# A change to a kernel

A Trainium2 kernel in raw Bass. Each change is traced through the code before it is run; then its result is given, and at the end why.

## The inputs

From the reference program:

~~~python
kernel_name = 'mk_metaformer_d1_conv_nchw1024_d4a4d3'
~~~

The reference program's inputs, by name, type and shape:

~~~text
x: float32 [1, 1024, 64, 64]
L0_conv_log_A: float32 [64]
L0_conv_dt_w: float32 [1, 64]
L0_conv_dt_b: float32 [1]
L0_conv_ln_w: float32 [64, 64]
L0_conv_ln_b: float32 [64, 64]
L0_ffn_in_proj_w: float32 [4096, 1024]
L0_ffn_conv1d_w: float32 [2048, 1, 4]
L0_ffn_conv1d_bias: float32 [2048]
L0_ffn_x_proj_w: float32 [96, 2048]
L0_ffn_dt_proj_w: float32 [2048, 64]
L0_ffn_dt_proj_bias: float32 [2048]
L0_ffn_A_log: float32 [2048, 16]
L0_ffn_D: float32 [2048]
L0_ffn_conv1d_b_w: float32 [2048, 1, 4]
L0_ffn_conv1d_b_bias: float32 [2048]
L0_ffn_x_proj_b_w: float32 [96, 2048]
L0_ffn_dt_proj_b_w: float32 [2048, 64]
L0_ffn_dt_proj_b_bias: float32 [2048]
L0_ffn_A_b_log: float32 [2048, 16]
L0_ffn_D_b: float32 [2048]
L0_ffn_out_proj_w: float32 [1024, 2048]
~~~

## The kernel

This version passes the check below. Parts that the changes do not touch are left out, as marked.

~~~python
from contextlib import ExitStack
import concourse.bass as bass
from concourse import mybir
F32 = mybir.dt.float32
ALU = mybir.AluOpType
ACT = mybir.ActivationFunctionType
P = 128
C = 1024
HW = 4096
ROW = 64
NT = HW // P
KT = C // P
DI = 2048
DB = DI // P
NS = 16
R = 64
XO = R + 2 * NS
T = 512
NCH = HW // T
TB = T // P
TAPS = 4
HALO = TAPS - 1
G = 4
# ... lines 24 to 37 stand in the diff
    eng.wait_ge(sem, value)
    eng.sem_inc(passed, 1)
class Scope:
    def __init__(self, nc, stage):
        self.nc, self.stage, self.stack, self.sems = nc, stage, ExitStack(), []
    def __enter__(self):
# ... lines 44 to 50 left out
    def sb(self, name, shape):
        return self.stack.enter_context(self.nc.sbuf_tensor(f"{self.stage}_{name}", shape, F32))
# ... lines 53 to 59 left out
def stage_channel_norm(nc, passed, xn, ident, mean_w, mean_ps, x_d):
    NX = 3
    FULL, LEFT = NT // NX, NT % NX
    with Scope(nc, "n1") as sc:
        xin = sc.sb("xin", [P, NX, KT, P])
        zero = sc.sb("zero", [P, 512])
# ... lines 66 to 77 left out
        def _(pool):
            nc.gpsimd.memset(ident[:], 0.0).then_inc(const_ready, 1)
            pool.wait_ge(const_ready, 1)
            nc.gpsimd.affine_select(out=ident[:], in_=ident[:], compare_op=ALU.not_equal, fill=1.0, base=0,
                                    pattern=[[-1, P]], channel_multiplier=1).then_inc(const_ready, 1)
            nc.gpsimd.memset(mean_w[:], 1.0 / HW).then_inc(const_ready, 1)
            nc.gpsimd.memset(zero[:], 0.0).then_inc(const_ready, 1)
        @block.sync
        def _(sp):
# ... lines 87 to 91 left out
            with sp.Fori(0, FULL - 1) as j:
# ... lines 93 to 97 left out
        def _(pe):
# ... lines 99 to 101 left out
            def transpose(j, i):
                pe.wait_ge(x_loaded[i], (j + 1) * LOAD)
                pe.wait_ge(normalised, j * NX + i + 1)
                for k in range(KT):
                    last = nc.tensor.matmul(xt[:, i, k * P:(k + 1) * P], xin[:, i, k], ident[:], is_transpose=True,
                                            start=(k % 4 == 0), stop=(k % 4 == 3))
                last.then_inc(transposed, 1)
# ... lines 109 to 124 left out
        def _(dve):
            def statistics(j, i):
                dve.wait_ge(transposed, j * NX + i + 1)
                for h in range(2):
                    last = nc.vector.bn_stats(stats[:, i, h], xt[:, i, h * 512:(h + 1) * 512])
                last.then_inc(chain, 1)
# ... lines 131 to 133 left out
                nc.vector.tensor_scalar(mv[:, i, 1:2], mv[:, i, 1:2], EPS_C, None, ALU.add).then_inc(var_ready, 1)
            def normalise(j, i):
# ... lines 136 to 138 left out
                nc.vector.tensor_scalar(xn[:, ds(j * (NX * C) + i * C, C)], xt[:, i], mv[:, i, 0:1],
                                        rstd[:, i:i + 1], ALU.subtract, ALU.mult).then_inc(normalised, 1)
# ... lines 141 to 160 left out
def stage_pixel_variance(nc, xn, mean_w, mean_ps, rstd2):
    with Scope(nc, "n2") as sc:
        sq = sc.sb("sq", [P, 2, C])
        zero = sc.sb("zero", [P, 512])
# ... lines 165 to 169 left out
        def _(pool):
            nc.gpsimd.memset(zero[:], 0.0).then_inc(zero_ready, 1)
# ... lines 172 to 191 left out
        def _(pe):
# ... lines 193 to 196 left out
            with pe.Fori(0, NT // 2) as j:
                for s in range(2):
                    pe.wait_ge(squared, j * 2 + s + 1)
                    for h in range(2):
                        last = nc.tensor.matmul(var_ps[:, h * 512:(h + 1) * 512], mean_w[:],
                                                sq[:, s, h * 512:(h + 1) * 512], start=False, stop=False)
                    last.then_inc(summed, 1)
            for h in range(2):
                last = nc.tensor.matmul(var_ps[:, h * 512:(h + 1) * 512], zero[:, 0:P], zero[:], start=False, stop=True)
            last.then_inc(var_done, 1)
def stage_channel_scan(nc, passed, xn, ident, rstd2, mv, x_d, lnw_d, lnb_d, dtw_d, dtb_d, loga_d):
    with Scope(nc, "n3") as sc:
# ... lines 209 to 213 left out
        decay = sc.sb("decay", [P, 2, C])
        scanned = sc.sb("scanned", [P, 2, C])
        stats, mv_t = sc.sb("stats", [P, 2, 2, 6]), sc.sb("mv_t", [P, 2, 2])
        dt_ps = sc.ps("dt_ps", [P, 2, C])
        xt = sc.ps("xt", [P, 2, C])
        par_loaded, x_loaded = sc.sem("par_loaded"), [sc.sem("x_loaded0"), sc.sem("x_loaded1")]
        scaled, normed, dt_done = sc.sem("scaled"), sc.sem("normed"), sc.sem("dt_done")
        ab_done, log_done, relu_done = sc.sem("ab_done"), sc.sem("log_done"), sc.sem("relu_done")
        sp_done, decay_done, scan_done = sc.sem("sp_done"), sc.sem("decay_done"), sc.sem("scan_done")
        transposed, added, chain = sc.sem("transposed"), sc.sem("added"), sc.sem("chain")
        achain, setup = sc.sem("achain"), sc.sem("setup")
# ... lines 225 to 237 left out
        def _(pool):
            def scale(j):
# ... lines 240 to 255 left out
        def _(dve):
# ... lines 257 to 270 left out
            def scan(j):
# ... lines 272 to 281 left out
                for s in range(2):
                    hold(dve, added, j * 2 + s + 3, passed)
                    for h in range(2):
                        last = nc.vector.bn_stats(stats[:, s, h], xn[:, ds(j * (2 * C) + s * C + h * 512, 512)])
# ... lines 286 to 298 left out
        def _(act):
            def affine(j):
                for s in range(2):
                    act.wait_ge(scaled, j * 2 + s + 1)
                    nc.scalar.activation(xn[:, ds(j * (2 * C) + s * C, C)], xn[:, ds(j * (2 * C) + s * C, C)],
                                         ACT.Identity, bias=lnb[:, ds(j * 2 + s, 1)],
                                         scale=lnw[:, ds(j * 2 + s, 1)]).then_inc(normed, 1)
            def step(j, after=True):
# ... lines 307 to 317 left out
                for s in range(2):
                    act.wait_ge(sp_done, j * 2 + s + 1)
                    act.wait_ge(scan_done, j * 2 + s + 1)
                    nc.scalar.activation(decay[:, s], sp_[:, s], ACT.Exp,
                                         scale=aneg[:, ds(j * 2 + s, 1)]).then_inc(decay_done, 1)
            nc.scalar.preload_act_table_set("natural_log_exp_and_others")
            act.wait_ge(par_loaded, 5 * LOAD)
            affine(0)
            nc.scalar.activation(aneg[:], aneg[:], ACT.Exp).then_inc(achain, 1)
# ... lines 327 to 330 left out
            act.sem_inc(scan_done, 2)
# ... lines 332 to 335 left out
        def _(pe):
            def dt_rows(j, ahead):
                for s in range(2):
# ... lines 339 to 341 left out
                    for h in range(2):
                        last = nc.tensor.matmul(dt_ps[:, s, h * 512:(h + 1) * 512], row_w[:],
                                                xn[:, ds(j * (2 * C) + s * C + h * 512, 512)], start=True, stop=True)
                    last.then_inc(dt_done, 1)
            def transpose(j):
                for s in range(2):
                    pe.wait_ge(x_loaded[s], (j + 1) * LOAD)
                    pe.wait_ge(added, j * 2 + s + 1)
                    for k in range(KT):
                        last = nc.tensor.matmul(xt[:, s, k * P:(k + 1) * P], xin[:, s, k], ident[:], is_transpose=True,
                                                start=(k % 4 == 0), stop=(k % 4 == 3))
                    last.then_inc(transposed, 1)
            pe.wait_ge(setup, 4)
# ... lines 355 to 359 left out
def stage_token_norm(nc, xn, ident, mv, hnT_d, x1T_d, x_pad_d):
    with Scope(nc, "n4") as sc:
# ... lines 362 to 364 left out
        zero = sc.sb("zero", [P, DB * NS])
# ... lines 366 to 377 left out
        def _(pool):
            nc.gpsimd.memset(zero[:], 0.0).then_inc(zero_ready, 1)
# ... lines 380 to 384 left out
        def _(dve):
            dve.sem_inc(x_copied, 2)
            nc.vector.tensor_scalar(rstd[:], mv3[:, :, 1], EPS_T, None, ALU.add).then_inc(chain, 1)
# ... lines 388 to 390 left out
            nc.vector.scalar_tensor_tensor(nmr[:], mv3[:, :, 0], -1.0, rstd[:], ALU.mult,
                                           ALU.mult).then_inc(stats_ready, 1)
# ... lines 393 to 398 left out
        def _(act):
# ... lines 400 to 402 left out
            with act.Fori(0, NT // 2) as j:
                for s in range(2):
                    act.wait_ge(stats_ready, 1)
                    act.wait_ge(hn_t, j * 2 + s + 1)
                    nc.scalar.activation(hn[:, s], xn[:, ds(j * (2 * C) + s * C, C)], ACT.Identity,
                                         bias=nmr[:, ds(j * 2 + s, 1)],
                                         scale=rstd[:, ds(j * 2 + s, 1)]).then_inc(normed, 1)
                for s in range(2):
                    act.wait_ge(hn_t, j * 2 + s + 3)
                    act.wait_ge(hn_stored[s], (j + 1) * LOAD)
                    nc.scalar.activation(hn_out[:, s], hn_ps[:, s], ACT.Copy).then_inc(hn_copied, 1)
        @block.tensor
        def _(pe):
            pe.sem_inc(hn_t, 2)
            pe.sem_inc(x_t, 2)
            with pe.Fori(0, NT // 2) as j:
                for s in range(2):
                    pe.wait_ge(x_moved, j * 2 + s + 1)
                    pe.wait_ge(x_copied, j * 2 + s + 1)
                    for k in range(KT):
                        last = nc.tensor.matmul(x_ps[:, s, k * P:(k + 1) * P], xs[:, s, k * P:(k + 1) * P], ident[:],
                                                is_transpose=True, start=(k % 4 == 0), stop=(k % 4 == 3))
                    last.then_inc(x_t, 1)
                    pe.wait_ge(normed, j * 2 + s + 1)
                    pe.wait_ge(hn_copied, j * 2 + s + 1)
                    for k in range(KT):
                        last = nc.tensor.matmul(hn_ps[:, s, k * P:(k + 1) * P], hn[:, s, k * P:(k + 1) * P], ident[:],
                                                is_transpose=True, start=(k % 4 == 0), stop=(k % 4 == 3))
                    last.then_inc(hn_t, 1)
        @block.sync
        def _(sp):
# ... lines 434 to 437 left out
            for side in (0, HALO + HW):
                sp.dma_start(x_pad_d[:, side:side + HALO].rearrange("(b p) t -> p b t", p=P),
                             zero[:, 0:DB * HALO].rearrange("p (b t) -> p b t", t=HALO)).then_inc(zero_stored, LOAD)
            with sp.Fori(0, NT // 2) as j:
# ... lines 442 to 452 left out
def stage_scan(nc, ident, hnT_d, winx_d, winz_d, wx_d, wdt_d, convp_d, par_d, skip_d,
               x_pad_d, xc_d, z_d, bc_d, yT_d):
    with Scope(nc, "scan") as sc:
        hn = sc.sb("hn", [P, KT, T])
        win = sc.sb("win", [P, 2, KT, P])
        diag = sc.sb("diag", [P, 2, TAPS, P])
        wx = sc.sb("wx", [P, 2, XO])
# ... lines 460 to 466 stand in the diff
        convp = sc.sb("convp", [P, 2 * DB, TAPS + 1])
        prm = sc.sb("prm", [P, 2 * DB, NPAR])
# ... lines 469 to 480 stand in the diff
        yT = sc.ps("yT", [P, TB, P])
# ... lines 482 to 490 stand in the diff
        HALF = NCH * DB
        NU = 2 * HALF
        NA = 2
        NPL = 2
        SCR = 4 * NW - 3
        def back(i):
            return i % NU < HALF
        def direction(i):
            return 1 if back(i) else 0
        def block_of(i):
            return (0 if back(i) else DB) + i % DB
        def t0(chunk):
# ... lines 503 to 512 stand in the diff
        def decay(b, n):
            return prm[:, block_of(b), n:n + 1]
        NORMAL = dict(into=(0, 2), diag=1, copy=7, conv=5, xc=10, proj=11)
        EARLY = dict(into=(0, 2), diag=1, copy=5, conv=5, xc=8, proj=8)
        LATER = dict(into=(8, 10), diag=6, copy=11, conv=11, xc=12, proj=13)
        def inputs_of(b):
            if b == 0:
                return [(DB, EARLY), (DB + 1, LATER)]
            return [(b + DB + 1, NORMAL)] if b + DB + 1 < NU else []
        def in_steps_of(b):
            if not back(b):
# ... lines 524 to 529 stand in the diff
        def stored_to(b):
            return (2 * DB + sum(stores_of(i) for i in range(b + 1))) * LOAD
        block = sc.block()
        @block.sync
        def _(sp):
            def load_win(i):
                src = winx_d if back(i) else winz_d
                sp.dma_start(win[:, i % 2], src[i % DB]).then_inc(win_in[i % 2], LOAD)
            def load_hn(chunk):
                sp.dma_start(hn[:], hnT_d.rearrange("(k p) t -> p k t", p=P)[:, :, ds(t0(chunk), T)]
                             ).then_inc(S["hn_loaded"], LOAD)
            def load_a(a):
                s, db, t = a % 2, a % DB, t0(a // DB)
                if back(a):
# ... lines 544 to 547 left out
                sp.dma_start(wx[:, s], wx_d[direction(a)][db]).then_inc(a_in[s], LOAD)
            def load_p(b):
                sp.dma_start(wdt[:, b % 2], wdt_d[direction(b)][b % DB]).then_inc(p_in[b % 2], LOAD)
                sp.dma_start(xc[:, b % 2], xc_d[b % HALF]).then_inc(p_in[b % 2], LOAD)
            def store_bc(chunk):
                hold(sp, S["proj_copied"], chunk + 1, S["passed"])
                sp.dma_start(bc_d[chunk % NCH], proj[R:XO, :]).then_inc(S["bc_stored"], LOAD)
            def broadcast(chunk, c, g):
                b = chunk * DB - 1
                if chunk and c == 0:
                    hold(sp, S["w_done"], b * NS + g * G + G, S["passed"])
                elif chunk:
                    in_v, in_p = (sum(n < (g + 1) * G for n in ns) for ns in (VN, PN))
                    hold(sp, S["hc_done"], b * NV + in_v + 2, S["passed"])
                    hold(sp, S["hp_done"], b * NP + in_p + NP, S["passed"])
                dst, sem = ((bcast_b, b_loaded), (bcast_c, c_loaded))[c]
                k = chunk % NCH
                src = bc_d[k:k + 1, c * NS + g * G:c * NS + (g + 1) * G].rearrange("o n t -> (o n) t")
                sp.dma_start(dst[:, g * G:(g + 1) * G], src.partition_broadcast(P)).then_inc(sem[g], LOAD)
            def store_x(a):
                if back(a):
                    hold(sp, S["in_copied"], a + 3, S["passed"])
                    sp.dma_start(x_pad_d[ds(a % DB * P, P), ds(t0(a // DB) + HALO, T)],
                                 x[:, a % 2, 0:T]).then_inc(S["stored"], LOAD)
            def store_xc(a):
                hold(sp, S["xc_copied"], a + 3, S["passed"])
                sp.dma_start(xc_d[a % HALF], xc_out[:, a % 2]).then_inc(S["stored"], LOAD)
            def before_scan(a):
                store_x(a)
                store_xc(a)
                hold(sp, S["stored"], (a + 1) * 2 * LOAD, S["passed"])
                hold(sp, S["proj_mm"], a + 1, S["passed"])
# ... lines 580 to 592 left out
            def unit(b):
                chunk, at = b // DB, b % DB
# ... lines 595 to 604 left out
                sp.dma_start(yT_d[direction(b - 1)][(b - 1) % HALF + 1 if b else 0],
                             y_out[:, (b + 1) % 2]).then_inc(S["stored"], LOAD)
# ... lines 607 to 619 left out
                if at == DB - 1 and more:
                    broadcast(chunk + 1, 1, 0)
                    broadcast(chunk + 1, 0, 3)
                for a, _ in inputs_of(b):
                    store_xc(a)
                if at == DB - 1 and more:
                    broadcast(chunk + 1, 1, 1)
                if not back(b):
                    hold(sp, S["in_copied"], b + 3, S["passed"])
                    sp.dma_start(z_d[ds(at * P, P), ds(t0(chunk), T)], z_out[:, b % 2]).then_inc(S["stored"], LOAD)
                hold(sp, S["stored"], stored_to(b), S["passed"])
                for a, _ in inputs_of(b):
                    hold(sp, S["proj_mm"], a + 1, S["passed"])
                    if a + 2 < NU:
                        if back(a + 2):
                            load_win(a + 2)
                        load_a(a + 2)
                if HALF <= b + 2 < NU:
                    load_win(b + 2)
            for d in range(2):
                i = (1 - d) * DB
                sp.dma_start(par[:, i:i + DB], par_d[d].rearrange("u p k -> p u k")).then_inc(S["par_loaded"], LOAD)
                sp.dma_start(convp[:, i:i + DB], convp_d[d].rearrange("u p k -> p u k")).then_inc(S["par_loaded"], LOAD)
# ... lines 643 to 646 left out
            for d in range(2):
                for db in range(DB):
                    i = (1 - d) * DB + db
                    sp.dma_start(skip[:, i:i + 1], skip_d[d][db]).then_inc(S["skip_loaded"], LOAD)
            for j in range(DB // 2):
                for a in (j * 2, j * 2 + 1):
                    if a + 2 < DB:
                        hold(sp, S["in_mm"], a + 1, S["passed"])
# ... lines 655 to 660 left out
            hold(sp, S["yT_copied"], NU + 1, S["passed"])
            sp.dma_start(yT_d[0][HALF], y_out[:, 1]).then_inc(S["stored"], LOAD)
            hold(sp, S["stored"], stored_to(NU - 1) + LOAD, S["passed"])
        @block.tensor
        def _(pe):
            def dt_matmul(b):
                pe.wait_ge(p_in[b % 2], (b // 2 + 1) * (NPL * LOAD))
                pe.wait_ge(S["proj_copied"], b // DB + 1)
                nc.tensor.matmul(dt_ps[:], wdt[:, b % 2], proj[0:R, :], start=True, stop=True).then_inc(S["dt_mm"], 1)
            def in_proj(s, i0, i1, bank=in_ps[:]):
                for i in range(i0, i1):
                    last = nc.tensor.matmul(bank, win[:, s, i], hn[:, i], start=(i == 0), stop=(i == KT - 1))
                if i1 == KT:
                    last.then_inc(S["in_mm"], 1)
            def convolution(s, rev, bank=dt_ps[:]):
                for i in range(TAPS):
                    at = HALO - i if rev else i
# ... lines 678 to 691 stand in the diff
                    pe.wait_ge(win_in[s], (j + 1) * LOAD)
                    pe.wait_ge(S["hn_loaded"], LOAD)
                    in_proj(s, 0, KT, bank=h[:, s])
                for s in range(2):
                    pe.wait_ge(S["xc_copied"], j * 2 + s + 1)
                    pe.wait_ge(S["diag_done"], j * (2 * TAPS) + s * TAPS + TAPS)
                    pe.wait_ge(S["in_copied"], j * 2 + s + 3)
                    convolution(s, True, bank=da[:, s])
# ... lines 700 to 711 stand in the diff
            def conv_step(a, b):
                pe.wait_ge(S["dt_read"], min(b + 2, NU))
                pe.wait_ge(S["xc_copied"], a + 2)
                pe.wait_ge(S["diag_done"], a * TAPS + TAPS)
                if back(a):
                    pe.wait_ge(S["in_copied"], a + 3)
                else:
                    pe.wait_ge(a_in[a % 2], (a // 2 + 1) * (NA * LOAD))
                convolution(a % 2, back(a))
# ... lines 721 to 732 stand in the diff
                    if n in POOL_AT:
                        i = POOL_AT.index(n)
                        pe.wait_ge(S["hp_done"], b * NP + i + 1 + NP)
                        for tb in range(TB):
                            last = nc.tensor.matmul(yT[:, tb], hp[:, i, tb * P:(tb + 1) * P], ident[:],
                                                    is_transpose=True, start=False, stop=False)
                        last.then_inc(S["hp_used"], 1)
                    early = b + 2 < NU and (b + 2) % DB
                    late = b == 0 or (b + 1) % DB == 0
                    if n == 0 and late and b + 1 < NU:
                        pe.wait_ge(S["dt_read"], b + 1)
                        if b:
                            pe.wait_ge(S["xc_copied"], min(b + DB + 1, NU) + 2)
                        dt_matmul(b + 1)
                    if n == DT_AT and early:
                        pe.wait_ge(S["dt_read"], b + 2)
                        pe.wait_ge(S["xc_copied"], min(b + DB + 2, NU) + 2)
# ... lines 750 to 761 stand in the diff
                            nc.tensor.matmul(yT[:, tb], ud[:, tb * P:(tb + 1) * P], ident[:],
                                             is_transpose=True, start=False, stop=False)
                    if n in VN:
                        i = VN.index(n)
                        pe.wait_ge(S["hc_done"], b * NV + i + 3)
# ... lines 767 to 784 stand in the diff
        @block.scalar
# ... lines 786 to 795 stand in the diff
            def delta_step(b):
                act.wait_ge(S["ln_done"], b + 1)
                if b:
                    act.wait_ge(S["du_done"], b)
                nc.scalar.activation(delta[:, b % 2], v[:], ACT.Identity, bias=decay(b, BIAS_HIGH)
                                     ).then_inc(S["delta_done"], 1)
            def in_copy(i):
                act.wait_ge(S["in_mm"], i + 1)
                out = x[:, i % 2, 0:T] if back(i) else z_out[:, i % 2]
                nc.scalar.activation(out, in_ps[:], ACT.Copy).then_inc(S["in_copied"], 1)
            def xc_copy(s, db, bank=dt_ps[:]):
                nc.scalar.activation(xc_out[:, s], bank, ACT.Identity,
# ... lines 808 to 814 stand in the diff
                nc.scalar.activation(proj[:], proj_ps[0:XO, :], ACT.Copy).then_inc(S["proj_copied"], 1)
            def yT_copy(b):
                if b >= 1:
# ... lines 818 to 823 stand in the diff
                                         scale=convp[:, ds(db, 1), i:i + 1].rearrange("p u k -> p (u k)")
                                         ).then_inc(S["diag_done"], 1)
            def save(b, n):
# ... lines 827 to 833 stand in the diff
                    act.wait_ge(a_in[s], (j + 1) * (NA * LOAD))
                    act.wait_ge(S["conv_mm"], j * 2 + s + 1)
                    diagonal(s, j * 2 + s)
                    act.wait_ge(S["in_mm"], j * 2 + s + 1)
                    nc.scalar.activation(x[:, s, 0:T], h[:, s], ACT.Copy).then_inc(S["in_copied"], 1)
                for s in range(2):
                    act.wait_ge(S["conv_mm"], j * 2 + s + 3)
                    xc_copy(s, j * 2 + s, da[:, s])
            def unit(b):
                s, nxt, ins = b % 2, b + 1 < NU, inputs_of(b)
                for n in range(NS):
                    save(b, n)
                    if n == 0:
                        act.wait_ge(S["delta_done"], b + 1)
                    nc.scalar.activation(da[:, n % 2], delta[:, s], ACT.Exp,
                                         scale=decay(b, n)).then_inc(S["exp_done"], 1)
                    if n == 0 and b % DB == DB - 1 and nxt:
                        proj_copy(b // DB + 1)
                    for a, when in ins:
                        if n == when["diag"]:
                            act.wait_ge(S["conv_mm"], a + 1)
                            diagonal(a % 2, block_of(a))
                    if n == 2:
                        yT_copy(b - 1)
# ... lines 858 to 864 stand in the diff
                            if back(i):
                                act.wait_ge(a_in[i % 2], (i // 2 + 1) * (NA * LOAD))
                            else:
                                act.wait_ge(S["stored"], stored_to(b - 2))
                            in_copy(i)
                    if nxt and n == (7 if late else 5):
                        ln_step(b + 1)
                    if nxt and n == (8 if late else 6):
                        delta_step(b + 1)
                    if n == 10:
                        act.wait_ge(S["skip_loaded"], 2 * DB * LOAD)
                        act.wait_ge(S["u_done"], b + 1)
                        act.wait_ge(S["yT_copied"], b + 1)
                        nc.scalar.activation(ud[:], u[:, s], ACT.Copy,
                                             scale=skip[:, block_of(b):block_of(b) + 1]).then_inc(S["ud_done"], 1)
                    for a, when in ins:
                        if n == when["xc"]:
# ... lines 882 to 907 stand in the diff
            for b in range(NU):
                unit(b)
# ... lines 910 to 918 stand in the diff
                hold(pool, S["ud_done"], b + 1, S["passed"])
                nc.gpsimd.tensor_scalar(u[:, s], xc[:, s], 10.0, -10.0, ALU.min, ALU.max).then_inc(S["u_done"], 1)
                pool.wait_ge(S["u_done"], b + 1)
                pool.wait_ge(S["delta_done"], b + 1)
                nc.gpsimd.tensor_tensor(du[:, s], delta[:, s], u[:, s], ALU.mult).then_inc(S["du_done"], 1)
            def weigh_b(b, g, single=False):
                s = b % 2
                pool.wait_ge(S["du_done"], b + 1)
                pool.wait_ge(b_loaded[g], (b // DB + 1) * LOAD)
                pool.wait_ge(S["scan_done"], b * NS + (g * G + G - NW * G + SCR))
                if single:
                    for i in range(G):
                        nc.gpsimd.tensor_tensor(w[:, g, i], du[:, s], bcast_b[:, g * G + i],
                                                ALU.mult).then_inc(S["w_done"], 1)
                else:
                    nc.gpsimd.tensor_tensor(w[:, g], du[:, s].unsqueeze(1).to_broadcast([P, G, T]),
                                            bcast_b[:, g * G:(g + 1) * G], ALU.mult).then_inc(S["w_done"], G)
            def weigh_c(b, i):
                n = PN[i]
# ... lines 938 to 964 stand in the diff
            for b in range(NU):
                unit(b)
        @block.vector
        def _(dve):
            def scan(b, n):
# ... lines 970 to 980 stand in the diff
                dve.wait_ge(c_loaded[n // G], (b // DB + 1) * LOAD)
                dve.wait_ge(S["scan_done"], b * NS + n + 1 + SCR)
# ... lines 983 to 1005 stand in the diff
                unit(b)
def stage_out(nc, passed, ident, yf_d, yb_d, z_d, wout_d, x1T_d, out_d):
    with Scope(nc, "out") as sc:
        wout = sc.sb("wout", [P, KT, DB, P])
        yg = sc.sb("yg", [P, 2, DB, T])
# ... lines 1011 to 1015 left out
        zero, one, minus = sc.sb("zero", [P, T]), sc.sb("one", [P, T]), sc.sb("minus", [P, T])
# ... lines 1017 to 1028 left out
        def chunks(eng, prepare, project, ahead=0):
            def step(c, g, q):
# ... lines 1031 to 1033 left out
                elif not (isinstance(c, int) and c + 2 == NCH):
                    prepare(c + 2, g, q2 - KT)
                project(c, g, q)
# ... lines 1037 to 1040 left out
            with eng.Fori(0, NCH // 2 - 1) as i:
# ... lines 1042 to 1046 left out
            for q in range(KT):
                project(NCH - 1, 1, q)
        @block.sync
        def _(sp):
            sp.sem_inc(o_stored[0], LOAD)
            sp.sem_inc(o_stored[1], LOAD)
            def prepare(c, g, q):
                for s in range(2):
                    db, i = 2 * q + s, slot(q, s)
                    hold(sp, gated, c * DB + db + 1, passed)
# ... lines 1057 to 1064 left out
            def project(c, g, q):
                s = q % 2
                hold(sp, o_done, c * KT + q + 1, passed)
                sp.dma_start(x1[:, s], x1T_d[q * P:(q + 1) * P, ds(c * T, T)]).then_inc(x_loaded[s], LOAD)
                hold(sp, o_done, c * KT + q + 3, passed)
                sp.dma_start(out_d[q * P:(q + 1) * P, ds(c * T, T)], o[:, s]).then_inc(o_stored[s], LOAD)
# ... lines 1071 to 1074 left out
        def _(pool):
            nc.gpsimd.memset(zero[:], 0.0).then_inc(const_ready, 1)
            nc.gpsimd.memset(one[:], 1.0).then_inc(const_ready, 1)
            nc.gpsimd.memset(minus[:], -1.0).then_inc(const_ready, 1)
            def prepare(c, g, q):
                for s in range(2):
                    i = slot(q, s)
                    pool.wait_ge(y_loaded[i], y_loads(c, q))
                    nc.gpsimd.tensor_tensor(yf[:, i], yf[:, i], yb[:, i], ALU.add).then_inc(summed, 1)
# ... lines 1084 to 1093 left out
        def _(pe):
            def prepare(c, g, q):
                for s in range(2):
# ... lines 1097 to 1099 left out
                    for tb in range(TB):
                        last = nc.tensor.matmul(yt_ps[:, s, tb * P:(tb + 1) * P], yf[:, slot(q, s), tb * P:(tb + 1) * P],
                                                ident[:], is_transpose=True, start=(tb == 0), stop=(tb == TB - 1))
                    last.then_inc(yt_done, 1)
            def project(c, g, q):
                pe.wait_ge(w_loaded[q], LOAD)
                if q == 0:
                    pe.wait_ge(gated, c * DB + DB + NY)
                pe.wait_ge(o_read, c * KT + q + 1)
                for b in range(DB):
                    last = nc.tensor.matmul(o_ps[:, q % 2], wout[:, q, b], yg[:, g, b], start=(b == 0),
                                            stop=(b == DB - 1))
                last.then_inc(o_mm, 1)
            chunks(pe, prepare, project)
        @block.vector
        def _(dve):
# ... lines 1116 to 1119 left out
            def prepare(c, g, q):
                for s in range(2):
# ... lines 1122 to 1124 left out
                    nc.vector.tensor_tensor(yg[:, g, u], yt_ps[:, s], sz[:, slot(q, s)], ALU.mult).then_inc(gated, 1)
            def project(c, g, q):
                s = q % 2
                def after(step):
                    hold(dve, o_step, c * (KT * STEPS) + (q * STEPS + step), passed)
                dve.wait_ge(const_ready, 3)
                dve.wait_ge(o_mm, c * KT + q + 1)
                dve.wait_ge(o_stored[s], c * (KT // 2 * LOAD) + (q // 2 + 1) * LOAD)
                nc.vector.tensor_copy(o[:, s], o_ps[:, s]).then_inc(o_read, 1)
                dve.wait_ge(o_read, c * KT + q + 3)
                nc.vector.tensor_tensor(test[:, s], o[:, s], o[:, s], ALU.not_equal).then_inc(o_step, 1)
                after(1)
                nc.vector.copy_predicated(o[:, s], test[:, s].bitcast(u32), zero[:]).then_inc(o_step, 1)
                for step, (op, bound, value) in ((2, (ALU.is_gt, FMAX, one)), (4, (ALU.is_lt, -FMAX, minus))):
                    dve.wait_ge(o_step, c * (KT * STEPS) + (q * STEPS + step))
                    nc.vector.tensor_scalar(test[:, s], o[:, s], bound, None, op).then_inc(o_step, 1)
                    after(step + 1)
                    nc.vector.copy_predicated(o[:, s], test[:, s].bitcast(u32), value[:]).then_inc(o_step, 1)
                dve.wait_ge(o_step, c * (KT * STEPS) + (q * STEPS + STEPS))
                dve.wait_ge(x_loaded[s], c * (KT // 2 * LOAD) + (q // 2 + 1) * LOAD)
                nc.vector.tensor_tensor(o[:, s], o[:, s], x1[:, s], ALU.add).then_inc(o_done, 1)
            chunks(dve, prepare, project)
def metaformer(nc, x, dt_w, dt_b, log_a, ln_w, ln_b, winx, winz, wout, wx, wdt, convp, par, skip, out):
# ... lines 1148 to 1153 left out
    yT = [scratch(f"yT{d}", (NCH * DB + 1, P, TB, P)) for d in range(2)]
    with Scope(nc, "all") as top:
        ident = top.sb("ident", [P, P])
        passed = top.sem("passed")
# ... lines 1158 to 1206 left out
~~~

## The check

Each version is built for the chip and then run in the instruction-level simulator with its race detector on. The run must end, and the outputs must be finite and agree with the reference within bounds. A version can fail by a data race, a semaphore race, a deadlock, NaN or inf, wrong values, a read of memory that it has not written, or a refusal by the build. The simulator fills memory that was never written with NaN and refuses most reads of bytes that still belong to an earlier tile.

## Change 1, to the kernel above

~~~diff
--- before.py
+++ after.py
@@ -24,14 +24,18 @@
 NG = NS // G
 NOUT = 6
 PN = [2, 5, 8, 11]
-VN = [n for n in range(NS) if n not in PN]
-NV, NP = len(VN), len(PN)
+TN = [4, 10]
+SN = sorted(PN + TN)
+VN = [n for n in range(NS) if n not in SN]
+NV, NP, NTN, NSN = len(VN), len(PN), len(TN), len(SN)
+NHS = 4
 NW = 4
 EPS_C, EPS_HW, EPS_T = 1e-6, 1e-5, 1e-5
 FMAX = 3.4028234663852886e38
 LOAD = 16
-NPAR = NS + 4
-BIAS, BIAS_HIGH, BIAS_LOW, ONE = range(NS, NPAR)
+NPAR = NS + 5
+RAISED, UPPER, BIAS_HIGH, BIAS_LOW1, ONE = range(NS, NPAR)
+DT_MIN, DT_MAX = 1e-5, 1.0
 def ds(start, n):
     return bass.ds(start, n)
 def hold(eng, sem, value, passed):
@@ -460,7 +464,6 @@
         x = sc.sb("x", [P, 2, T + HALO])
         xc_out = sc.sb("xc_out", [P, 2, T])
         z_out = sc.sb("z_out", [P, 2, T])
-        zero = sc.sb("zero", [P, T])
         proj = sc.sb("proj", [XO, T])
         bcast_b, bcast_c = sc.sb("bcast_b", [P, NS, T]), sc.sb("bcast_c", [P, NS, T])
         par, skip = sc.sb("par", [P, 2 * DB, 1 + NS]), sc.sb("skip", [P, 2 * DB])
@@ -469,12 +472,13 @@
         wdt = sc.sb("wdt", [R, 2, P])
         xc = sc.sb("xc", [P, 2, T])
         state = sc.sb("state", [P, 2 * DB * NS])
-        v, dt = sc.sb("v", [P, T]), sc.sb("dt", [P, T])
+        v = sc.sb("v", [P, T])
         delta, u, du = (sc.sb(n, [P, 2, T]) for n in ("delta", "u", "du"))
         ud = sc.sb("ud", [P, T])
         w = sc.sb("w", [P, NW, G, T])
         hc = sc.sb("hc", [P, NOUT, T])
-        hs, hp = sc.sb("hs", [P, NP, T]), sc.sb("hp", [P, NP, T])
+        hs, hp = sc.sb("hs", [P, NHS, T]), sc.sb("hp", [P, NP, T])
+        c_diag, h_turned = sc.sb("c_diag", [P, NTN, TB, P]), sc.sb("h_turned", [P, T])
         y_out = sc.sb("y_out", [P, 2, TB, P])
         da = sc.ps("da", [P, 2, T])
         h = sc.ps("h", [P, 2, T])
@@ -482,9 +486,10 @@
         proj_ps = sc.ps("proj_ps", [P, T])
         dt_ps, in_ps = sc.ps("dt_ps", [P, T]), sc.ps("in_ps", [P, T])
         names = ("setup", "hn_loaded", "diag_done", "in_mm", "in_copied", "conv_mm", "xc_copied", "proj_mm",
-                 "proj_closed", "proj_copied", "bc_stored", "dt_mm", "dt_read", "v_done", "mag_done", "ln_done",
-                 "delta_done", "par_loaded", "skip_loaded", "prm_step", "u_done", "du_done", "ud_done", "exp_done", "w_done",
-                 "scan_done", "hc_done", "h_saved", "hc_used", "hp_done", "hp_used", "yT_copied", "stored", "passed")
+                 "proj_copied", "bc_stored", "dt_mm", "dt_read", "v_done", "mag_done", "ln_done",
+                 "delta_done", "par_loaded", "skip_loaded", "prm_step", "prm_shifted", "u_done", "du_done", "ud_done", "exp_done", "w_done",
+                 "scan_done", "hc_done", "h_saved", "hc_used", "hp_done", "hp_used", "yT_copied", "stored", "passed",
+                 "c_diag_done", "h_turn_mm", "h_turn_copied", "h_turned_used")
         S = {n: sc.sem(n) for n in names}
         b_loaded, c_loaded = [sc.sem(f"b_loaded{g}") for g in range(NG)], [sc.sem(f"c_loaded{g}") for g in range(NG)]
         a_in, p_in, win_in = ([sc.sem(f"{n}{s}") for s in range(2)] for n in ("a_in", "p_in", "win_in"))
@@ -503,10 +508,14 @@
             return (NCH - 1 - chunk) * T if chunk < NCH else (chunk - NCH) * T
         def flip(b, ap):
             return ap[:, ::-1] if back(b) else ap
-        def h_slot(n):
-            if n in PN:
-                return hs[:, PN.index(n)]
-            return h[:, VN.index(n) % 2]
+        def h_slot(b, n):
+            if n in SN:
+                return hs[:, (b * NSN + SN.index(n)) % NHS]
+            return h[:, (b * NV + VN.index(n)) % 2]
+        def hc_slot(b, n):
+            return hc[:, (b * NV + VN.index(n)) % NOUT]
+        def in_copies(b):
+            return min(b + DB + 2, HALF) if back(b) else b + 1
         def state_of(b, n):
             i = block_of(b) * NS + n
             return state[:, i:i + 1]
@@ -524,6 +533,10 @@
                 return [(b, NORMAL)]
             return [(a, when) for a, when in inputs_of(b) if back(a)]
         POOL_AT = [5, 8, 11, 14]
+        def turn_steps(b):
+            if b == 0:
+                return dict(mm=(12, 14), copy=(NS - 1, NS - 1), add=(14, NS - 1))
+            return dict(mm=(8, 12), copy=(12, NS - 1), add=(12, NS - 1))
         SKIP, DT_AT = 11, 13
         def stores_of(b):
             return 1 + sum(2 if back(a) else 1 for a, _ in inputs_of(b)) + (0 if back(b) else 1)
@@ -678,14 +691,25 @@
                     last = nc.tensor.matmul(bank, diag[:, s, i], x[:, s, at:at + T], start=(i == 0),
                                             stop=(i == TAPS - 1))
                 last.then_inc(S["conv_mm"], 1)
-            def project(s):
-                nc.tensor.matmul(proj_ps[0:XO, :], wx[:, s], xc_out[:, s], start=False,
-                                 stop=False).then_inc(S["proj_mm"], 1)
-            def open_projection():
-                nc.tensor.matmul(proj_ps[0:XO, :], zero[:, 0:XO], zero[:], start=True, stop=False)
-            def close_projection():
-                nc.tensor.matmul(proj_ps[0:XO, :], zero[:, 0:XO], zero[:], start=False,
-                                 stop=True).then_inc(S["proj_closed"], 1)
+            def project(a):
+                nc.tensor.matmul(proj_ps[0:XO, :], wx[:, a % 2], xc_out[:, a % 2], start=(a % DB == 0),
+                                 stop=(a % DB == DB - 1)).then_inc(S["proj_mm"], 1)
+            def turn(b, k):
+                pe.wait_ge(S["scan_done"], b * NS + TN[k] + 1 + SCR)
+                pe.wait_ge(S["in_copied"], in_copies(b) + 2)
+                if b * NTN + k:
+                    pe.wait_ge(S["h_turn_copied"], b * NTN + k)
+                for tb in range(TB):
+                    last = nc.tensor.matmul(in_ps[:, tb * P:(tb + 1) * P], h_slot(b, TN[k])[:, tb * P:(tb + 1) * P],
+                                            ident[:], is_transpose=True, start=(tb == 0), stop=(tb == TB - 1))
+                last.then_inc(S["h_turn_mm"], 1)
+            def add_turned(b, k):
+                pe.wait_ge(S["h_turn_copied"], b * NTN + k + 1)
+                pe.wait_ge(S["c_diag_done"], b // DB * NTN + k + 1)
+                for tb in range(TB):
+                    last = nc.tensor.matmul(yT[:, tb], c_diag[:, k, tb], h_turned[:, tb * P:(tb + 1) * P],
+                                            start=False, stop=False)
+                last.then_inc(S["h_turned_used"], 1)
             def before_scan(j):
                 for s in range(2):
                     pe.wait_ge(S["in_copied"], j * 2 + s + 1)
@@ -700,12 +724,14 @@
                 for s in range(2):
                     pe.wait_ge(S["xc_copied"], j * 2 + s + 3)
                     pe.wait_ge(a_in[s], (j + 1) * (NA * LOAD))
-                    project(s)
-            def in_step(i, half):
+                    project(j * 2 + s)
+            def in_step(i, half, b):
                 if half == 0:
                     pe.wait_ge(win_in[i % 2], (i // 2 + 1) * LOAD)
                     pe.wait_ge(S["hn_loaded"], (i // DB + 1) * LOAD)
                     pe.wait_ge(S["in_copied"], i + 2)
+                    if b:
+                        pe.wait_ge(S["h_turn_copied"], b * NTN)
                     in_proj(i % 2, 0, KT // 2)
                 else:
                     in_proj(i % 2, KT // 2, KT)
@@ -721,12 +747,9 @@
             def project_step(a):
                 if a % DB == 0:
                     pe.wait_ge(S["proj_copied"], a // DB)
-                    open_projection()
                 pe.wait_ge(S["xc_copied"], a + 3)
                 pe.wait_ge(a_in[a % 2], (a // 2 + 1) * (NA * LOAD))
-                project(a % 2)
-                if a % DB == DB - 1:
-                    close_projection()
+                project(a)
             def unit(b):
                 ins = inputs_of(b)
                 for n in range(NS):
@@ -750,12 +773,18 @@
                         dt_matmul(b + 2)
                     for i, when in in_steps_of(b):
                         if n in when["into"]:
-                            in_step(i, when["into"].index(n))
+                            in_step(i, when["into"].index(n), b)
                     for a, when in ins:
                         if n == when["conv"]:
                             conv_step(a, b)
                         if n == when["proj"]:
                             project_step(a)
+                    turns = turn_steps(b)
+                    for k in range(NTN):
+                        if n == turns["add"][k] and n > turns["mm"][k]:
+                            add_turned(b, k)
+                        if n == turns["mm"][k]:
+                            turn(b, k)
                     if n == SKIP:
                         pe.wait_ge(S["ud_done"], b + 3)
                         for tb in range(TB):
@@ -767,18 +796,16 @@
                         if i == 0:
                             pe.wait_ge(S["yT_copied"], b + 1)
                         for tb in range(TB):
-                            last = nc.tensor.matmul(yT[:, tb], hc[:, i % NOUT, tb * P:(tb + 1) * P],
+                            last = nc.tensor.matmul(yT[:, tb], hc_slot(b, n)[:, tb * P:(tb + 1) * P],
                                                     ident[:], is_transpose=True, start=(i == 0 and tb == 0),
                                                     stop=(i == NV - 1 and tb == TB - 1))
                         last.then_inc(S["hc_used"], 1)
             pe.sem_inc(S["hc_used"], NOUT)
             pe.sem_inc(S["hp_used"], NP)
             pe.sem_inc(S["conv_mm"], 2)
-            pe.wait_ge(S["setup"], 3)
-            open_projection()
-            with pe.Fori(0, DB // 2) as j:
+            pe.wait_ge(S["setup"], 2)
+            for j in range(DB // 2):
                 before_scan(j)
-            close_projection()
             dt_matmul(0)
             for b in range(NU):
                 unit(b)
@@ -786,10 +813,15 @@
         def _(act):
             def dt_read(b):
                 act.wait_ge(S["dt_mm"], b + 1)
-                nc.scalar.activation(dt[:], dt_ps[:], ACT.Identity, bias=decay(b, BIAS)).then_inc(S["dt_read"], 1)
+                nc.scalar.activation(v[:], dt_ps[:], ACT.Relu, bias=decay(b, RAISED)).then_inc(S["dt_read"], 1)
+            def clip_step(b):
+                act.wait_ge(S["dt_read"], b + 1)
+                nc.scalar.activation(v[:], v[:], ACT.Relu, bias=decay(b, UPPER), scale=-1.0
+                                     ).then_inc(S["v_done"], 1)
             def exp_step(b):
                 act.wait_ge(S["v_done"], b + 1)
-                nc.scalar.activation(v[:], v[:], ACT.Exp, bias=decay(b, BIAS_LOW)).then_inc(S["mag_done"], 1)
+                nc.scalar.activation(v[:], v[:], ACT.Exp, bias=decay(b, BIAS_LOW1), scale=-1.0
+                                     ).then_inc(S["mag_done"], 1)
             def ln_step(b):
                 act.wait_ge(S["mag_done"], b + 1)
                 nc.scalar.activation(v[:], v[:], ACT.Ln, bias=decay(b, ONE)).then_inc(S["ln_done"], 1)
@@ -808,7 +840,7 @@
                                      bias=convp[:, ds(db, 1), TAPS:TAPS + 1].rearrange("p u k -> p (u k)")
                                      ).then_inc(S["xc_copied"], 1)
             def proj_copy(chunk):
-                act.wait_ge(S["proj_closed"], chunk + 1)
+                act.wait_ge(S["proj_mm"], (chunk + 1) * DB)
                 if chunk:
                     act.wait_ge(S["bc_stored"], chunk * LOAD)
                     act.wait_ge(S["dt_mm"], chunk * DB)
@@ -818,6 +850,11 @@
                     act.wait_ge(S["stored"], stored_to(b - 1))
                 act.wait_ge(S["hc_used"], (b + 1) * NV + NOUT)
                 nc.scalar.activation(y_out[:, b % 2], yT[:], ACT.Copy).then_inc(S["yT_copied"], 1)
+            def turn_copy(b, k):
+                act.wait_ge(S["h_turn_mm"], b * NTN + k + 1)
+                if b * NTN + k:
+                    act.wait_ge(S["h_turned_used"], b * NTN + k)
+                nc.scalar.activation(h_turned[:], in_ps[:], ACT.Copy).then_inc(S["h_turn_copied"], 1)
             def diagonal(s, db):
                 for i in range(TAPS):
                     nc.scalar.activation(diag[:, s, i], ident[:], ACT.Copy,
@@ -827,7 +864,7 @@
                 act.wait_ge(S["scan_done"], b * NS + (n - 1 + SCR))
                 unit_, n_ = (b, n - 2) if n >= 2 else (b - 1, NS - 2 + n)
                 col = 0 if back(unit_) else T - 1
-                nc.scalar.activation(state_of(unit_, n_), h_slot(n_)[:, col:col + 1],
+                nc.scalar.activation(state_of(unit_, n_), h_slot(unit_, n_)[:, col:col + 1],
                                      ACT.Copy).then_inc(S["h_saved"], 1)
             def before_scan(j):
                 for s in range(2):
@@ -858,7 +895,9 @@
                     late = b == 0 or (b + 1) % DB == 0
                     if nxt and n == (4 if late else 1):
                         dt_read(b + 1)
-                    if nxt and n == (5 if late else 4):
+                    if nxt and n == (5 if late else 2):
+                        clip_step(b + 1)
+                    if nxt and n == (6 if late else 4):
                         exp_step(b + 1)
                     for i, when in in_steps_of(b):
                         if n == when["copy"]:
@@ -882,26 +921,30 @@
                             act.wait_ge(a_in[a % 2], (a // 2 + 1) * (NA * LOAD))
                             act.wait_ge(S["conv_mm"], a + 3)
                             xc_copy(a % 2, block_of(a))
+                    for k in range(NTN):
+                        if n == turn_steps(b)["copy"][k]:
+                            turn_copy(b, k)
             act.sem_inc(S["in_copied"], 2)
             act.sem_inc(S["xc_copied"], 2)
             act.sem_inc(S["exp_done"], NS + 1)
             act.sem_inc(S["ud_done"], 2)
             nc.scalar.preload_act_table_set("natural_log_exp_and_others")
-            act.wait_ge(S["setup"], 3)
+            act.wait_ge(S["setup"], 2)
             act.wait_ge(S["par_loaded"], 4 * LOAD)
             nc.scalar.activation(prm[:, :, 0:NS], par[:, :, 1:1 + NS], ACT.Exp).then_inc(S["prm_step"], 1)
-            nc.scalar.activation(prm[:, :, BIAS], par[:, :, 0], ACT.Copy).then_inc(S["prm_step"], 1)
             nc.scalar.activation(prm[:, :, BIAS_HIGH], par[:, :, 0], ACT.Relu).then_inc(S["prm_step"], 1)
-            act.wait_ge(S["prm_step"], 3)
+            act.wait_ge(S["prm_step"], 2)
             nc.scalar.mul(prm[:, :, 0:NS], prm[:, :, 0:NS], -1.0).then_inc(S["prm_step"], 1)
             nc.scalar.activation(prm[:, :, ONE], prm[:, :, BIAS_HIGH], ACT.Exp, scale=-1.0
                                  ).then_inc(S["prm_step"], 1)
-            act.wait_ge(S["prm_step"], 6)
+            act.wait_ge(S["prm_step"], 4)
+            act.wait_ge(S["prm_shifted"], 3)
             with act.Fori(0, DB // 2) as j:
                 before_scan(j)
             proj_copy(0)
-            act.wait_ge(S["setup"], 4)
+            act.wait_ge(S["setup"], 3)
             dt_read(0)
+            clip_step(0)
             exp_step(0)
             ln_step(0)
             delta_step(0)
@@ -910,9 +953,14 @@
             yT_copy(NU - 1)
         @block.gpsimd
         def _(pool):
-            def clip_v(b):
-                hold(pool, S["dt_read"], b + 1, S["passed"])
-                nc.gpsimd.tensor_scalar(v[:], dt[:], 1.0, 1e-5, ALU.min, ALU.max).then_inc(S["v_done"], 1)
+            def make_diagonal(b, k):
+                n = TN[k]
+                pool.wait_ge(c_loaded[n // G], (b // DB + 1) * LOAD)
+                if b:
+                    pool.wait_ge(S["h_turned_used"], (b - 1) * NTN + k + 1)
+                nc.gpsimd.tensor_tensor(c_diag[:, k], bcast_c[:, n].rearrange("p (b t) -> p b t", t=P),
+                                        ident[:].unsqueeze(1).to_broadcast([P, TB, P]), ALU.mult
+                                        ).then_inc(S["c_diag_done"], 1)
             def scan_input(b):
                 s = b % 2
                 pool.wait_ge(p_in[s], (b // 2 + 1) * (NPL * LOAD))
@@ -938,27 +986,26 @@
                 pool.wait_ge(c_loaded[n // G], (b // DB + 1) * LOAD)
                 pool.wait_ge(S["scan_done"], b * NS + (n + 1 + SCR))
                 pool.wait_ge(S["hp_used"], b * NP + i + 1)
-                nc.gpsimd.tensor_tensor(hp[:, i], hs[:, i], bcast_c[:, n], ALU.mult).then_inc(S["hp_done"], 1)
+                nc.gpsimd.tensor_tensor(hp[:, i], h_slot(b, n), bcast_c[:, n], ALU.mult).then_inc(S["hp_done"], 1)
             def unit(b):
                 nxt = b + 1 < NU
                 weigh_b(b, 2)
-                if nxt:
-                    clip_v(b + 1)
                 weigh_c(b, 0)
                 weigh_b(b, 3)
                 weigh_c(b, 1)
                 if nxt:
                     scan_input(b + 1)
                 weigh_c(b, 2)
+                if b % DB == 0:
+                    for k in range(NTN):
+                        make_diagonal(b, k)
                 if nxt:
                     weigh_b(b + 1, 0)
                 weigh_c(b, 3)
                 if nxt:
                     weigh_b(b + 1, 1)
             pool.sem_inc(S["hp_done"], NP)
-            nc.gpsimd.memset(zero[:], 0.0).then_inc(S["setup"], 1)
             nc.gpsimd.memset(state[:], 0.0).then_inc(S["setup"], 1)
-            clip_v(0)
             scan_input(0)
             weigh_b(0, 0, single=True)
             weigh_b(0, 1)
@@ -970,11 +1017,15 @@
                 dve.wait_ge(S["exp_done"], b * NS + n + 1 + NS + 1)
                 if n < G or n % G == 0:
                     dve.wait_ge(S["w_done"], b * NS + (n + 1 if n < G else n + G))
-                if n in PN:
-                    dve.wait_ge(S["hp_done"], b * NP + PN.index(n) + 1)
+                if n in SN:
+                    g = b * NSN + SN.index(n) - NHS
+                    if g >= 0 and SN[g % NSN] in PN:
+                        dve.wait_ge(S["hp_done"], g // NSN * NP + PN.index(SN[g % NSN]) + 1 + NP)
+                    elif g >= 0:
+                        dve.wait_ge(S["h_turn_mm"], g // NSN * NTN + TN.index(SN[g % NSN]) + 1)
                 else:
                     dve.wait_ge(S["hc_done"], b * NV + VN.index(n) + 1)
-                nc.vector.tensor_tensor_scan(flip(b, h_slot(n)), flip(b, da[:, n % 2]), flip(b, w[:, n // G, n % G]),
+                nc.vector.tensor_tensor_scan(flip(b, h_slot(b, n)), flip(b, da[:, n % 2]), flip(b, w[:, n // G, n % G]),
                                              state_of(b, n), ALU.mult, ALU.add).then_inc(S["scan_done"], 1)
             def weigh(b, n):
                 i = VN.index(n)
@@ -983,23 +1034,26 @@
                 dve.wait_ge(S["hc_used"], b * NV + i + 1)
                 if b + 1 < NU or n < NS - 2:
                     dve.wait_ge(S["h_saved"], b * NS + n + 3)
-                nc.vector.tensor_tensor(hc[:, i % NOUT], h_slot(n), bcast_c[:, n], ALU.mult).then_inc(S["hc_done"], 1)
+                nc.vector.tensor_tensor(hc_slot(b, n), h_slot(b, n), bcast_c[:, n], ALU.mult).then_inc(S["hc_done"], 1)
             def unit(b):
                 for n in range(NS):
                     scan(b, n)
                     if n in PN:
-                        weigh(b, n - 2)
-                        weigh(b, n - 1)
-                    if n in (NS - 3, NS - 1):
-                        weigh(b, n - 1)
-                        weigh(b, n)
+                        ready = (n - 2, n - 1)
+                    else:
+                        ready = (n - 1, n) if n in (NS - 3, NS - 1) else ()
+                    for m in ready:
+                        if m in VN:
+                            weigh(b, m)
             dve.sem_inc(S["scan_done"], SCR)
             dve.sem_inc(S["hc_done"], 2)
             nc.vector.memset(yT[:], 0.0).then_inc(S["setup"], 1)
-            dve.wait_ge(S["prm_step"], 3)
-            nc.vector.tensor_tensor(prm[:, :, BIAS_LOW], prm[:, :, BIAS], prm[:, :, BIAS_HIGH],
-                                    ALU.subtract).then_inc(S["prm_step"], 1)
-            dve.wait_ge(S["setup"], 3)
+            dve.wait_ge(S["par_loaded"], 4 * LOAD)
+            nc.vector.tensor_scalar(prm[:, :, RAISED], par[:, :, 0], -DT_MIN, None, ALU.add).then_inc(S["prm_shifted"], 1)
+            nc.vector.tensor_scalar(prm[:, :, BIAS_LOW1], par[:, :, 0], 0.0, DT_MAX, ALU.min,
+                                    ALU.add).then_inc(S["prm_shifted"], 1)
+            nc.vector.memset(prm[:, :, UPPER], DT_MAX - DT_MIN).then_inc(S["prm_shifted"], 1)
+            dve.wait_ge(S["setup"], 2)
             dve.wait_ge(S["proj_copied"], 1)
             nc.vector.memset(h[:], 0.0).then_inc(S["setup"], 1)
             for b in range(NU):
~~~

### Trace

1. The diff, hunk by hunk.
   - Constants: `TN = [4, 10]` is new. `SN` = [2,4,5,8,10,11], `VN` = [0,1,3,6,7,9,12,13,14,15], NV=10, NP=4, NTN=2, NSN=6, NHS=4. `prm` gets 21 columns.
   - Buffers: `zero` and `dt` go, while `c_diag` and `h_turned` arrive. `hs` keeps four slots but is now a ring.
   - Semaphores: `proj_closed` goes. `prm_shifted`, `c_diag_done`, `h_turn_mm`, `h_turn_copied` and `h_turned_used` arrive.
   - Helpers: `h_slot(b, n)`, `hc_slot`, `in_copies` and `turn_steps`.
   - PE: `project` carries start/stop itself, `turn` and `add_turned` are new, `in_step` gets a wait, and the pre-scan loop is unrolled.
   - ACT: the clip moves here as two Relu passes, `turn_copy` is new, and the `setup` counts change.
   - Pool: `clip_v` goes and `make_diagonal` arrives.
   - DVE: new slot waits in `scan`, a new `ready` rule for `weigh`, and new `prm` columns.

2. Space in the scan scope, per partition. Whole-KiB buffers: hn 16, win 8, diag 4, xc_out 4, z_out 4, proj 2, bcast 64, xc 4, v 2, delta/u/du 12, ud 2, w 32, hc 12, hs 8, hp 8, c_diag 4, h_turned 2, y_out 4. These make 192 KiB = 196608 B. The rest: wx 768, x 4120, par 2176, skip 128, convp 640, prm 2688, wdt 1024, state 2048 = 13592 B. With `ident` (512 B) the total is 210712 B, against about 208 KiB. It fits on the printed allocations; lines 1158 to 1206 are left out.

3. Does startup still complete? `setup` gets the state memset (Pool) and the yT memset (DVE), so `wait_ge(setup, 2)` on PE, ACT and DVE is met. The h memset then gives 3 before `dt_read(0)`. ACT waits for `prm_step` 4, which comes from four ACT instructions, and for `prm_shifted` 3, which comes from three DVE ones. `par_loaded` precedes both readers of `par`. DVE needs `proj_copied` 1, which needs `proj_mm` 16, and the pre-scan loop supplies 16 projections. Startup is met.

4. The projection's zero matmuls. Block a=0 now has `start` and a=15 has `stop`. One bank and the same partitions 0 to 95 are written each time, so the first matmul clears the bits and overwrites, and the others add. Later chunks wait for `proj_copied >= a // DB` before the restart. This is sound.

5. The clip on ACT. `v = relu(dt + bias - 1e-5)`, then `relu(UPPER - v)`, then `exp(-v + min(bias, 0) + 1)`. Since 1 minus the second value is the clipped dt, the old exponent is reproduced. Is v overwritten too early? `dt_read(b+1)` comes at n=1 or 4, after ACT waited for `delta_done >= b + 1` at n=0, and that marks the last read of v. This closes.

6. Which `weigh` comes where on DVE? n=2: 0,1. n=5: 3. n=8: 6,7. n=11: `ready = (9, 10)`, so only 9. n=13: 12,13. n=15: 14,15. All ten are covered. In every case `scan(b, n)` is issued first, and the weighs of that n follow it. The h slots alternate by VN index, and the wait for `hc_done >= b*NV + idx + 1` covers the user two back.

7. The `hs` ring in unit 0. Slots by SN index mod 4: n=2→0, 4→1, 5→2, 8→3, 10→0, 11→1.
   - n=10 has g=4-4=0, `SN[0]=2`, and waits for `hp_done >= 0 + 0 + 1 + 4` = 5, from Pool's `weigh_c(0,0)`. That one needs scan 2 only, so it is met.
   - n=11 has g=5-4=1, `SN[1]=4`, not in PN. The wait is `dve.wait_ge(S["h_turn_mm"], 0 * NTN + 0 + 1)` = 1. It is needed, because slot 1 holds state 4 until `turn(0, 0)` has read it.

8. When does PE issue `turn(0, 0)`? `turn_steps(0)` returns `mm=(12, 14)`, so it comes in PE's iteration n=12. Can PE get there before DVE's scan 11? In iteration n=9, `n in VN` holds with i=5, and PE executes `pe.wait_ge(S["hc_done"], b * NV + i + 3)` = 8. The preload is `dve.sem_inc(S["hc_done"], 2)`, so six weighs are required. Before scan 11, DVE has issued weighs 0,1,3,6,7, which is five, for a value of 7. The sixth is `weigh(0, 9)`, issued in DVE's n=11 after `scan(0, 11)`.

9. This gives a cycle: DVE at scan 11 waits for `h_turn_mm` 1. PE at n=9 waits for `hc_done` 8. `weigh(0, 9)` stands behind scan 11 on DVE, and `turn(0, 0)` stands behind PE's n=9 wait. Does anything else raise either semaphore? The printed preloads are `hc_used`, `hp_used`, `conv_mm` on PE, `in_copied`, `xc_copied`, `exp_done`, `ud_done` on ACT, `hp_done` on Pool, and `scan_done`, `hc_done` on DVE. `h_turn_mm` has no preload, and its only increment is in `turn`. Both instruction streams issue in program order, so neither wait can be stepped over.

10. Is the cycle confined to unit 0? For b>=1 `mm=(8, 12)`, so `turn(b, 0)` comes in PE's n=8. It needs scan 4, and PE's earlier hc waits need weighs up to 7, issued in DVE's n=8, before scan 11. That order works. Only unit 0 postpones the turn, since `in_ps` there serves the LATER input projection with `into=(8, 10)`.

11. The remaining places, briefly. At the end of unit 0, `turn_copy(0,0)` at ACT n=15 releases `add_turned(0,0)` and then `turn(0,1)` on PE n=14. Both stand before PE's hc wait of that n, so no second cycle forms there. `make_diagonal` is an SBUF-only Pool multiply, which is legal. `save(0,0)` reads `h_slot(-1, 14)`, index (-10+8)%2=0, a zeroed slot. `hc_slot` keeps six slots, guarded by `hc_used`.

12. Weighing. No race or uninitialised read was found on the way to scan 11 of unit 0. The cycle in step 9 does not depend on timing and is met in the first scan unit, before any output is written. The forecast is a hang: DVE waits for a PE turn placed behind a PE wait for DVE's own later product.

Verdict before the run: it deadlocks (chance of passing: 3 in 100).

### Result

The version deadlocked.

~~~text
DeadlockException: Deadlock detected!
simulate(): machine quiescent with 41 timeline(s) still parked — deadlock:
  core 0 I-1597: parked on SemWait { wait: SyncWait { sync_type: semaphore, id: 105, ant_name: Some("scan_in_copied"), wait_mode: sem_ge_imm, wait_value: Some(20), wait_reg: None }, receive_overhead_ns: 0 }
  core 0 I-40583: parked on SemWait { wait: SyncWait { sync_type: semaphore, id: 104, ant_name: Some("scan_in_mm"), wait_mode: sem_ge_imm, wait_value: Some(18), wait_reg: None }, receive_overhead_ns: 8 }
  core 0 I-61947: parked on SemWait { wait: SyncWait { sync_type: semaphore, id: 126, ant_name: Some("scan_scan_done"), wait_mode: sem_ge_imm, wait_value: Some(25), wait_reg: None }, receive_overhead_ns: 8 }
  core 0 I-72047: parked on SemWait { wait: SyncWait { sync_type: semaphore, id: 136, ant_name: Some("scan_h_turn_mm"), wait_mode: sem_ge_imm, wait_value: Some(1), wait_reg: None }, receive_overhead_ns: 7 }
  core 0 I-7534: parked on SemWait { wait: SyncWait { sync_type: semaphore, id: 127, ant_name: Some("scan_hc_done"), wait_mode: sem_ge_imm, wait_value: Some(8), wait_reg: None }, receive_overhead_ns: 29 }
[cut]
~~~

## Trying a fix

Step 9 found it: `scan_h_turn_mm` 1 is DVE's wait at scan 11, `scan_hc_done` 8 PE's at n=9. The `ready` rule must supply `weigh(0, 9)` before scan 11; unlike a fifth `hs` slot, this needs no space. The printed message is cut.

~~~diff
--- before.py
+++ after.py
@@ -1039,5 +1039,7 @@
                 for n in range(NS):
                     scan(b, n)
-                    if n in PN:
+                    if n == TN[-1]:
+                        ready = (n - 1,)
+                    elif n in PN[:-1]:
                         ready = (n - 2, n - 1)
                     else:
~~~

`weigh(b, 9)` now follows scan 10, once, still in VN order. Its `h_saved` 12 in unit 0 comes from `save(0, 11)`, which needs only scans 0 to 9. PE then passes n=9, ACT copies input 17, and `turn(0, 0)` releases scan 11. No buffer, count or preload changes. The risk is a fault hidden behind the hang, in the turned products or in left-out lines; later waits and slot reuse check out on the printed code. Chance of passing: 83 in 100.

The patched version passed the check.

The run confirms that the hang is gone and that the later turns and slot waits hold in the simulator; the patched version was not run on a chip. The patch cures the cycle and keeps the whole change. It gives up some freedom: scan 11 now stands behind the product `weigh(b, 9)` in units after the first too, where step 10 found no cycle.

## Why change 1 failed

The code gives the rule: each engine meets its own waits in program order, so a wait may not depend on work placed behind another wait that in turn needs work placed behind the first. Before the change, each state in `PN` had its own `hs` slot, freed by Pool's product of the preceding unit, so no wait in `scan` itself was on a PE semaphore and `weigh(0, 9)` could follow scan 11. A chip would hang too (not run), since the Trainium skill's page on debugging hangs lists unsatisfiable semaphore waits as a cause.

The trace in hindsight. The forecast was right. Steps 7 to 9 decided it: the wait values that they derived are both in the message. Recounted: 196608 + 13592 + 512 = 210712 bytes. Step 2 leaves lines 1158 to 1206 open; the patched version has the same printed buffers and builds. Step 10 limits the cycle to unit 0; the repair leaves `turn_steps` as it was and moves one product in every unit. The passing run also settles the startup, projection and clip checks of steps 3 to 5 for the simulator.

To carry over. When an engine waits for another engine's instruction, as for the release of a ring slot, find every wait that precedes that instruction in its engine's program order, and check that none needs, directly or through a third engine, work which the waiting engine issues after its own wait; do this separately for the first unit when its schedule differs.
